# A change to a kernel

A Trainium2 kernel in raw Bass. Each change is traced through the code before it is run; then its result is given, and at the end why.

## The inputs

From the reference program:

~~~python
kernel_name = 'mk_cond_resid_d1_seqx_r2_c23976'
_drawn_inputs = setup_inputs
def setup_inputs(seed: int=0):
    np.random.seed(seed)
    _w = jnp.asarray
    def _rec_inputs():
        import jax
        import jax.numpy as jnp
        _rk = jax.random.key(seed)
        x = -0.0003929 + 0.9999 * jax.random.normal(jax.random.fold_in(_rk, 1), (8, 512, 512), jnp.float32)
        _lenS = 512 - jax.random.randint(jax.random.fold_in(_rk, 7), (8,), 0, max(1, 512 // 4) + 1, jnp.int32)
        _lenS2 = 512 - jax.random.randint(jax.random.fold_in(_rk, 8), (8,), 0, max(1, 512 // 4) + 1, jnp.int32)
        itok_B_0_2 = jax.random.randint(jax.random.fold_in(_rk, 11), (8,), 0, 3, jnp.int32)
        return (x, itok_B_0_2)
    x, itok_B_0_2 = _rec_inputs()
    def _L0_cond_setup():
        import jax, jax.numpy as jnp
        import numpy as np
        D_MODEL = 512
        D_FF = 2048
        N_EXPERTS = 5
        BATCH = 8
        SEQ = 1024
        def _gated_ffn(x, wi0, wi1, wo):
            g = jax.nn.gelu(x @ wi0, approximate=True)
            l = x @ wi1
            return g * l @ wo
        key = jax.random.key(seed)
        ks = jax.random.split(key, 12)
        s = 0.02
        inp = {'hidden_states': jax.random.normal(ks[0], (BATCH, SEQ, D_MODEL), jnp.float32), 'type_label': jax.random.randint(ks[1], (BATCH,), 0, N_EXPERTS, jnp.int32), 'Wi0': jax.random.normal(ks[2], (N_EXPERTS, D_MODEL, D_FF), jnp.float32) * s, 'Wi1': jax.random.normal(ks[3], (N_EXPERTS, D_MODEL, D_FF), jnp.float32) * s, 'Wo': jax.random.normal(ks[4], (N_EXPERTS, D_FF, D_MODEL), jnp.float32) * s, 'sWi0': jax.random.normal(ks[5], (D_MODEL, D_FF), jnp.float32) * s, 'sWi1': jax.random.normal(ks[6], (D_MODEL, D_FF), jnp.float32) * s, 'sWo': jax.random.normal(ks[7], (D_FF, D_MODEL), jnp.float32) * s, 'g0': jax.random.normal(ks[8], (2 * D_MODEL, D_MODEL), jnp.float32) * s, 'g1': jax.random.normal(ks[9], (D_MODEL, 2), jnp.float32) * s}
        return inp
    _L0_cond_all = _L0_cond_setup()
    _L0_cond_in = {k: v for k, v in _L0_cond_all.items() if k in ('Wi0', 'Wi1', 'Wo', 'sWi0', 'sWi1', 'sWo', 'g0', 'g1')}
    del _L0_cond_all
    return {'x': x, 'itok_B_0_2': itok_B_0_2, 'L0_cond_Wi0': _L0_cond_in['Wi0'], 'L0_cond_Wi1': _L0_cond_in['Wi1'], 'L0_cond_Wo': _L0_cond_in['Wo'], 'L0_cond_sWi0': _L0_cond_in['sWi0'], 'L0_cond_sWi1': _L0_cond_in['sWi1'], 'L0_cond_sWo': _L0_cond_in['sWo'], 'L0_cond_g0': _L0_cond_in['g0'], 'L0_cond_g1': _L0_cond_in['g1']}
def setup_inputs(seed=0):
    import zlib
    import numpy as np
    out = dict(_drawn_inputs(seed))
    spreads = {}
    factors = {'L0_cond_g0': 8.0, 'L0_cond_g1': 8.0}
    for name, (base, spread) in spreads.items():
        noise = np.random.default_rng([zlib.crc32(name.encode()), seed]).standard_normal(out[name].shape)
        drawn = base * np.exp(spread * noise) if base else spread * noise
        out[name] = jnp.asarray(drawn.astype(out[name].dtype))
    for name, factor in factors.items():
        out[name] = (out[name] * factor).astype(out[name].dtype)
    return out
~~~

## The kernel

This version passes the check below. Parts that the changes do not touch are left out, as marked.

~~~python
from contextlib import ExitStack
import concourse.bass as bass
from concourse import mybir
F32 = mybir.dt.float32
F32R = mybir.dt.float32r
I32 = mybir.dt.int32
ALU = mybir.AluOpType
ACT = mybir.ActivationFunctionType
AX = mybir.AxisListType
RADD = bass.bass_isa.ReduceOp.add
P = 128
HALF = 256
IDLE_MATMULS = 20
HI, LO = 0, 1
EXPERT, SHARED = 0, 1
GATE, LIN = 0, 1
P5, P1, P6, P2, P7, P3, P4 = range(7)
PRODUCTS = 7
# ... lines 19 to 21 left out
STEPS = 8
PAIR_STEPS = 3 * STEPS
PAIR_TURNS = 4 * STEPS
# ... lines 25 to 43 left out
def gelus(t):
    pair, q = divmod(t, PAIR_TURNS)
    wide = min(max(q - WIDE0, 0), 2 * STEPS)
    return 3 * (pair * PAIR_STEPS + q - wide + (wide + 1) // 2)
def products(t):
    pair, q = divmod(t, PAIR_TURNS)
    wide = min(max(q - WIDE0, 0), 2 * STEPS)
    return 3 * (pair * PAIR_STEPS + q - wide + wide // 2)
def a_splits(m, g):
    return 5 if m == 0 else m * 3 + (g + 4)
def x_splits(b, g):
    return 8 if b == 0 else b * 3 + (g + 6)
def build(nc, x_cols, x_rows, labels, experts, shared, g0_rows, g1_rows, out):
    BATCH, _, KC, TOK = x_cols.shape
    N_EXPERTS, CHUNKS, _, CHUNK_W = experts.shape
    D = KC * P
    MC = TOK // P
    WI = 2 * D
    NC = g0_rows.shape[1]
    PAIRS = BATCH // 2
    N_STEPS = PAIRS * PAIR_STEPS
    N_TURNS = PAIRS * PAIR_TURNS
    PAIR_ADDS = 2 * STEPS * MC
    assert CHUNK_W == WI + D and KC == 4 and MC == 4 and TOK == 2 * HALF and CHUNKS == 2 * STEPS and BATCH % 2 == 0
    with ExitStack() as ctx:
        def sb(name, shape, dt=F32):
            return ctx.enter_context(nc.sbuf_tensor(name, shape, dt))
        def sem(name):
            return ctx.enter_context(nc.semaphore(name))
        a_src = [sb(f"a_src{s}", [P, PRODUCTS, 2, 2, P]) for s in range(2)]
        a_op = [sb(f"a{p}", [P, PRODUCTS, 2, 2, P], F32R) for p in "hl"]
        raw_wo = sb("raw_wo", [P, 2, D])
        wo = [[sb(f"wo{s}{p}", [P, 2, D], F32R) for p in "hl"] for s in range(2)]
# ... lines 77 to 80 left out
        p5 = sb("p5", [P, 2, HALF])
        hs = [sb(f"hid{p}", [P, 2, 2, TOK], F32R) for p in "hl"]
        s_out = sb("s_out", [P, 2, MC, D])
        g0_sb = sb("g0_sb", [P, NC, D])
        g1_sb = sb("g1_sb", [P, 2, NC])
        gate_row = sb("gate_row", [P, 2, D])
        gate_sum = sb("gate_sum", [P, 2, NC])
        logit_prod = sb("logit_prod", [P, 2, NC])
# ... lines 89 to 95 left out
        gate_w = sb("gate_w", [P, 2])
        idle = sb("idle", [P, D], mybir.dt.bfloat16)
        labels_sb = sb("labels_sb", [1, BATCH], I32)
        x_res = g0_sb
        gate_prod = lin[:, 0, :, :].rearrange("p f t -> p (f t)")
# ... lines 101 to 107 stand in the diff
        ps_pv = ctx.enter_context(nc.psum_tensor("ps_pv", [P, 2, 512], F32))
        ps_p5, ps_v = ps_pv[:, 0, :], ps_pv[:, 1, :]
        ps_c11 = bank("ps_c11")
        ps_c21 = bank("ps_c21")
        ps_outs = ctx.enter_context(nc.psum_tensor("ps_outs", [P, MC, 512], F32))
        ps_out = [ps_outs[:, m, :] for m in range(MC)]
        def halves(ps):
# ... lines 115 to 120 stand in the diff
        x_loaded = sem("x_loaded")
        labels_loaded = sem("labels_loaded")
        gate_weights_loaded = sem("gate_weights_loaded")
        x_res_loaded = sem("x_res_loaded")
        last_rows_loaded = sem("last_rows_loaded")
# ... lines 126 to 130 left out
        a_ready = sem("a_ready")
        x_hi_done = sem("x_hi_done")
        x_ready = sem("x_ready")
        wo_hi_done = sem("wo_hi_done")
        wo_ready = sem("wo_ready")
        direct_done = sem("direct_done")
        p_done = [sem(f"p_done{i}") for i in range(PRODUCTS)]
        p1_copied = sem("p1_copied")
        p5_saved = sem("p5_saved")
        v_copied = sem("v_copied")
# ... lines 141 to 143 left out
        gelu_done = sem("gelu_done")
        product_done = sem("product_done")
        hid_hi_done = sem("hid_hi_done")
        hid_ready = sem("hid_ready")
# ... lines 148 to 150 left out
        row_spread = sem("row_spread")
        gate_prod_done = sem("gate_prod_done")
# ... lines 153 to 171 left out
        A_PLACE = {(0, 0): P1, (0, 1): P2, (1, 0): P7, (1, 1): P4}
        B_PLACE = {(0, 0): P1, (0, 1): P7, (1, 0): P2, (1, 1): P3}
        @block.sync
        def _(sp):
            label = {}
            def read_label(b):
                label[b] = sp.value_load(labels_sb[0:1, bass.ds(b, 1)], min_val=0, max_val=N_EXPERTS - 1)
            def chunk(n, i):
                pair, q = divmod(n, PAIR_STEPS)
                c = 2 * (q % STEPS) + i
                if is_wide(n):
                    return shared[c]
                return experts[bass.ds(label[2 * pair + (1 if q >= STEPS else 0)], 1), c].rearrange("e p w -> (e p) w")
            def load_a(n, i, j, done):
                sp.dma_start(a_src[n % 2][:, A_PLACE[i, j], :, :, :],
# ... lines 187 to 194 stand in the diff
            def load_gate(net):
                sp.dma_start(g0_sb[:, :, :], g0_rows[:, :, net, :]).then_inc(gate_weights_loaded, 16)
            def load_rows(b):
                sp.dma_start(x_res[:, :, :], x_rows[bass.ds(b, 1)].rearrange("b p m d -> (b p) m d")
                             ).then_inc(x_res_loaded, 16)
            def load_last_rows():
                sp.wait_ge(x_ready, x_splits(BATCH - 1, 2))
                for to, (m0, m1) in zip(last_rows, LAST_ROWS):
                    sp.dma_start(to, x_rows[BATCH - 1][:, m0:m1, :]).then_inc(last_rows_loaded, 16)
            def store(b):
                sp.dma_start(out[bass.ds(b, 1)].rearrange("b p m d -> (b p) m d"), s_out[:, b % 2, :, :]
                             ).then_inc(out_stored, 16)
            def first_loads():
                sp.dma_start(labels_sb[:, :], labels).then_inc(labels_loaded, 16)
                load_b(x_cols[0], 0, 0, first_b[B_PLACE[0, 0]])
                load_b(x_cols[0], 1, 0, first_b[B_PLACE[1, 0]])
                sp.wait_ge(labels_loaded, 16)
# ... lines 212 to 223 left out
                load_wo(0)
# ... lines 225 to 228 left out
            def next_a(n):
                if n + 2 < N_STEPS:
                    done = w_loaded[n % 2]
                    sp.wait_ge(a_ready, a_splits(n, 0))
                    load_a(n + 2, 0, 0, done)
                    load_a(n + 2, 0, 1, done)
                    sp.wait_ge(a_ready, a_splits(n, 1))
                    load_a(n + 2, 1, 0, done)
# ... lines 237 to 243 stand in the diff
                last = b == BATCH - 1
                if b == 0:
                    first_loads()
                elif b % 2 == 1 and not last:
                    read_label(b + 1)
                for c in range(STEPS):
                    next_a(n0 + c)
                    if c == 1 and b > 0:
                        sp.wait_ge(gate_prod_done, (b - 1) * 2 * NC + NC)
                        load_gate(EXPERT)
# ... lines 254 to 259 stand in the diff
                    if c == 3 and b == 0:
                        sp.dma_start(g1_sb[:, :, :], g1_rows).then_inc(gate_weights_loaded, 16)
                        load_gate(SHARED)
                    if c == 5:
                        if b == 0:
                            sp.wait_ge(x_ready, x_splits(0, 2))
                        else:
                            sp.wait_ge(mixed, b * 2)
                        if not last:
                            next_x(b + 1)
                        if b > 0:
                            store(b - 1)
# ... lines 272 to 278 stand in the diff
                for c in range(STEPS):
                    next_a(n0 + c)
                    next_wo(n0 + c)
            schedule(expert_pass, shared_pass)
            for m in range(MC):
                sp.wait_ge(last_mixed, m + 1)
                sp.dma_start(out[BATCH - 1, :, m, :], s_out[:, 1, m, :]).then_inc(out_stored, 16)
            sp.wait_ge(out_stored, 16 * (BATCH - 1 + MC))
        @block.tensor
        def _(pe):
            def product(i, j, h, ps, start):
                for a in (GATE, LIN):
                    for k in range(2):
                        for q, (ap, xp) in enumerate(PASSES):
                            mm = nc.tensor.matmul(ps[:, a * HALF:(a + 1) * HALF], a_op[ap][:, i, a, k, :],
                                                  x_op[xp][:, j, k, h, :],
                                                  start=(start and a == 0 and k == 0 and q == 0),
                                                  stop=(a == 1 and k == 1 and q == 2), skip_group_check=True)
                return mm
# ... lines 298 to 313 left out
            def direct(i, j, ps, start, order, columns=(GATE, LIN)):
                for q, (ap, xp, ready) in enumerate(order):
                    for done, count in ready:
                        pe.wait_ge(done, count)
# ... lines 318 to 324 left out
            def first_step():
# ... lines 326 to 328 left out
                direct(P2, P2, ps_c11, False, [(HI, HI, [(a_hi_done, 3), (x_hi_done, 2)]), (HI, LO, [(x_ready, 2)]),
                                               (LO, HI, [(a_ready, 3)])]).then_inc(direct_done, 1)
# ... lines 331 to 337 left out
                product(P4, P3, 0, ps_out[1], False).then_inc(direct_done, 1)
            def c11_taken(t):
                if is_gate(t):
                    pe.wait_ge(gelu_done, gelus(t) + 1)
                else:
                    pe.wait_ge(product_done, products(t) + 1)
            def expert_tile(m, b, n):
                c = n % STEPS
                start = c == 0
                if c == 0 and b == BATCH - 1:
                    pe.wait_ge(negative_copied, m + 1)
                    start = False
                elif c == 0 and b % 2 == 1:
                    pe.wait_ge(added, (b // 2 + 1) * PAIR_ADDS - MC + (m + 1))
                elif c == 0 and b > 0:
                    pe.wait_ge(out_copied, (b - 1) * MC + (m + 1))
                down(m, n % 2, start, c == STEPS - 1, hidden_of[0]).then_inc(down_done, 1)
# ... lines 355 to 361 left out
            def expert_step(n, c, b):
                t = first_turn(n)
                h = b % 2
                def operands(i):
                    if i in (P1, P7, P4):
                        pe.wait_ge(a_ready, 6 if n == 1 and i == P1 else a_splits(n, (P1, P7, P4).index(i)))
                    if n == 1 and i == P6:
                        pe.wait_ge(a_ready, a_splits(1, 0))
                    if n > 1 and c == 0 and i == P1:
                        pe.wait_ge(x_ready, x_splits(b, 2))
                    if n == 1 and i in (P5, P6, P7, P4):
                        pe.wait_ge(x_ready, {P5: 5, P6: 6, P7: 7, P4: 8}[i])
                operands(P1)
                c11_taken(t - 1)
                product(P1, P1, h, ps_c11, True).then_inc(p_done[P1], 1)
                operands(P5)
                if n > 1:
                    pe.wait_ge(c12_done, t - 1)
                product(P5, P5, h, ps_p5, True).then_inc(p_done[P5], 1)
# ... lines 381 to 388 stand in the diff
                product(P7, P7, h, ps_v, False).then_inc(p_done[P7], 1)
                product(P3, P3, h, ps_p5, False).then_inc(p_done[P3], 1)
                pe.wait_ge(hid_ready, n)
                pe.wait_ge(wo_ready, n)
# ... lines 393 to 396 left out
                else:
                    if n == 1:
                        pe.wait_ge(product_done, 2)
                    of = b - 1 if c == 0 else b
                    for m in range(MC):
                        expert_tile(m, of, n - 1)
                operands(P4)
                pe.wait_ge(u_copied, t)
                product(P4, P4, h, ps_c21, False).then_inc(p_done[P4], 1)
            def shared_turn(n, c, b, a):
                t = first_turn(n) + a
                if a == GATE:
                    pe.wait_ge(a_ready, a_splits(n, 0))
# ... lines 410 to 412 left out
                wide_product(P1, a, ps_c11[:, :], True).then_inc(p_done[P1], 1)
                pe.wait_ge(c12_done, t - 1)
                wide_product(P5, a, ps_p5, True).then_inc(p_done[P5], 1)
                pe.wait_ge(p1_copied, t)
                wide_product(P6, a, ps_v, False).then_inc(p_done[P6], 1)
                wide_product(P2, a, ps_c11[:, :], False).then_inc(p_done[P2], 1)
                if a == GATE:
                    pe.wait_ge(a_ready, a_splits(n, 1))
                pe.wait_ge(v_copied, t)
                wide_product(P7, a, ps_v, False).then_inc(p_done[P7], 1)
                wide_product(P3, a, ps_p5, False).then_inc(p_done[P3], 1)
                if a == (GATE if c > 0 else LIN):
                    pe.wait_ge(hid_ready, n)
                    pe.wait_ge(wo_ready, n)
                for m in range(MC):
                    if c > 0:
                        shared_tile(m, a, b, n - 1)
                    elif a == LIN:
                        expert_tile(m, b, n - 1)
                if a == GATE:
                    pe.wait_ge(a_ready, a_splits(n, 2))
# ... lines 434 to 440 stand in the diff
                    shared_turn(n0 + c, c, b, GATE)
                    shared_turn(n0 + c, c, b, LIN)
            pe.wait_ge(idle_ready, 1)
            for i in range(IDLE_MATMULS):
                nc.tensor.matmul(ps_v, idle[:, 0:P], idle[:, :], start=True, stop=True)
# ... lines 446 to 463 stand in the diff
            for m in range(2, MC):
                expert_tile(m, b, n - 1)
            pe.wait_ge(hid_ready, N_STEPS + 2)
            for m in range(2, MC):
                down(m, 1, False, True, last_hs).then_inc(last_down_done, 1)
        @block.scalar
        def _(sc):
            def a_hi(m, g):
                if m == 1:
                    sc.wait_ge(direct_done, 4)
                else:
                    sc.wait_ge(p_done[LAST_OF[g]], last_turn(m - 1))
                sc.wait_ge(sums_done, m * 3 - (1 if g == 0 else 0))
                i, j = GROUPS[g]
                nc.scalar.copy(a_op[HI][:, i:j, :, :, :], a_src[m % 2][:, i:j, :, :, :]).then_inc(a_hi_done, 1)
            def x_hi(b, g, t):
                if t > 0:
                    sc.wait_ge(p_done[P4], t)
                sc.wait_ge(x_sums_done, b * 4 + (3 if g == 0 else 4))
                i, j = GROUPS[g]
                nc.scalar.copy(x_op[HI][:, i:j, :, b % 2, :], x_src[:, i:j, :, :]).then_inc(x_hi_done, 1)
            def first_a_hi(i):
                sc.wait_ge(first_a[i], 16)
                nc.scalar.copy(a_op[HI][:, i, :, :, :], a_src[0][:, i, :, :, :]).then_inc(a_hi_done, 1)
            def second_a_hi(i):
                sc.wait_ge(direct_done, 2)
                sc.wait_ge(sums_done, i // 2 + 1)
                nc.scalar.copy(a_op[HI][:, i:i + 2, :, :, :], a_src[1][:, i:i + 2, :, :, :]).then_inc(a_hi_done, 1)
            def first_x_hi(i):
                if i in first_b:
# ... lines 494 to 503 stand in the diff
                    sc.wait_ge(down_done, downs(down_turn(n - 1)))
                if is_wide(n):
                    nc.scalar.copy(hs[HI][:, :, :, :], act[:, :, :, :]).then_inc(hid_hi_done, 1)
                else:
# ... lines 508 to 514 stand in the diff
            def c21_gelu(t):
                if is_lin(t):
                    return
                if t > 0:
                    sc.wait_ge(p_done[P4], t)
                if is_gate(t):
                    gelu(act[:, :, 1, 0:HALF], halves(ps_c21[:, :]))
                else:
                    gelu(act[:, GATE, 1, 0:HALF], ps_c21[:, 0:HALF])
            def c21_taken(t):
                if is_gate(t):
                    sc.wait_ge(gelu_done, gelus(t) + 3)
                else:
                    sc.wait_ge(product_done, products(t) + 3)
# ... lines 529 to 545 stand in the diff
            def negative(m):
                sc.wait_ge(added, PAIRS * PAIR_ADDS - MC + (m + 1))
                nc.scalar.activation(ps_out[m], s_out[:, 1, m, :], ACT.Copy, scale=-1.0).then_inc(negative_copied, 1)
            def copies_out(b, t):
                sc.wait_ge(x_ready, x_splits(b + 1, 2))
                for m in range(MC):
                    copy_out(m, b, t)
            def first_step():
                sc.wait_ge(idle_ready, 1)
                nc.scalar.activation(exp_warm[:, :], idle[:, 0:1], ACT.Gelu_apprx_tanh)
                for i in (P1, P2):
                    first_x_hi(i)
                for a in (GATE, LIN):
                    sc.wait_ge(first_a11[a], 16)
                    nc.scalar.copy(a_op[HI][:, P1, a, :, :], a_src[0][:, P1, a, :, :]).then_inc(a_hi_done, 1)
# ... lines 561 to 567 left out
                for i, done in ((P5, 1), (P6, 2)):
                    sc.wait_ge(x_sums_done, done)
# ... lines 570 to 575 left out
            def copy_p1(t):
                sc.wait_ge(p_done[P1], t)
                if t > 1:
                    sc.wait_ge(c22_done, t - 1)
                    sc.wait_ge(c12_done, t - 1)
                nc.scalar.copy(ps_v, ps_c11[:, :]).then_inc(p1_copied, 1)
            def save_p5(t):
                sc.wait_ge(p_done[P5], t)
                nc.scalar.copy(p5[:, :, :], halves(ps_p5)).then_inc(p5_saved, 1)
            def copy_v(t):
                sc.wait_ge(p_done[P6], t)
                sc.wait_ge(p5_saved, t)
                nc.scalar.copy(ps_p5, ps_v).then_inc(v_copied, 1)
            def copy_u(t):
                sc.wait_ge(p_done[P7], t)
                c21_taken(t - 1)
# ... lines 592 to 603 stand in the diff
                    sc.wait_ge(x_sums_done, 4)
                    nc.scalar.copy(x_op[HI][:, P7, :, 0, :], x_src[:, P7, :, :]).then_inc(x_hi_done, 1)
                    save_p5(t)
                else:
                    hid_hi(n - 1)
                    save_p5(t)
                copy_v(t)
                if n == 1:
                    hid_hi(0)
# ... lines 613 to 621 stand in the diff
                if new_x and c == STEPS - 1:
                    x_hi(b + 1, 1, t0)
                    x_hi(b + 1, 2, t0)
                sc.wait_ge(p_done[P2], t)
                if is_wide(n - 1):
                    sc.wait_ge(hid_ready, n)
                gelu(act[:, GATE, 0, 0:HALF], ps_c11[:, 0:HALF])
                copy_u(t)
                a_hi(n + 1, 0)
                sc.wait_ge(c22_done, t)
                sc.wait_ge(c12_done, t)
                gelu(act[:, GATE, :, HALF:TOK], act[:, GATE, :, HALF:TOK])
                if new_x and c == STEPS - 2:
# ... lines 635 to 641 left out
            def shared_gate(n, c, b):
# ... lines 643 to 649 left out
                sc.wait_ge(p_done[P2], t)
                sc.wait_ge(hid_ready, n)
# ... lines 652 to 685 left out
        def _(dve):
            def lo(to, of, hi, done):
                nc.vector.tensor_tensor(to, of, hi.bitcast(F32), ALU.subtract).then_inc(done, 1)
            def weight_sums(m, i):
# ... lines 690 to 694 left out
                if i == 0:
                    dve.wait_ge(w_loaded[s], (m + 1) // 2 * 64)
                    nc.vector.tensor_tensor(at(P5), at(P7), at(P4), ALU.add).then_inc(sums_done, 1)
# ... lines 698 to 701 left out
                else:
                    dve.wait_ge(sums_done, m * 3 - 1)
                    nc.vector.tensor_tensor(at(P3), at(P2), at(P6), ALU.subtract).then_inc(sums_done, 1)
            def a_lo(m, g):
                dve.wait_ge(a_hi_done, a_splits(m, g))
                i, j = GROUPS[g]
                lo(a_op[LO][:, i:j, :, :, :], a_src[m % 2][:, i:j, :, :, :], a_op[HI][:, i:j, :, :, :], a_ready)
            def x_lo(b, g):
# ... lines 710 to 712 left out
                lo(x_op[LO][:, i:j, :, h, :], x_src[:, i:j, :, :], x_op[HI][:, i:j, :, h, :], x_ready)
            def first_a_lo(i, count):
                dve.wait_ge(a_hi_done, count)
                lo(a_op[LO][:, i, :, :, :], a_src[0][:, i, :, :, :], a_op[HI][:, i, :, :, :], a_ready)
            def second_a_lo(i, count):
                dve.wait_ge(a_hi_done, count)
                lo(a_op[LO][:, i:i + 2, :, :, :], a_src[1][:, i:i + 2, :, :, :], a_op[HI][:, i:i + 2, :, :, :],
                   a_ready)
            def first_x_lo(i, count):
                dve.wait_ge(x_hi_done, count)
                lo(x_op[LO][:, i, :, 0, :], x_src[:, i, :, :], x_op[HI][:, i, :, 0, :], x_ready)
            def difference(i, one, other):
                nc.vector.tensor_tensor(x_src[:, i, :, :], x_src[:, one, :, :], x_src[:, other, :, :], ALU.subtract
# ... lines 726 to 732 stand in the diff
                    lo(hs[LO][:, :, :, :], act[:, :, :, :], hs[HI][:, :, :, :], hid_ready)
                else:
                    lo(hs[LO][:, 0, :, :], act[:, LIN, :, :], hs[HI][:, 0, :, :], hid_ready)
            def last_hid_lo(t0, t1, count):
                dve.wait_ge(hid_hi_done, count)
                lo(last_hs[LO][:, :, t0:t1], act[:, LIN, :, t0:t1], last_hs[HI][:, :, t0:t1], hid_ready)
            def c11_product(t):
                if is_lin(t):
                    dve.wait_ge(gelu_done, gelus(t - 1) + 1)
                    dve.wait_ge(p_done[P2], t)
                    nc.vector.tensor_tensor(act[:, :, 0, 0:HALF], act[:, :, 0, 0:HALF], halves(ps_c11[:, :]), ALU.mult
                                            ).then_inc(product_done, 1)
                else:
                    dve.wait_ge(gelu_done, gelus(t) + 1)
                    nc.vector.tensor_tensor(act[:, LIN, 0, 0:HALF], act[:, GATE, 0, 0:HALF], ps_c11[:, HALF:2 * HALF],
                                            ALU.mult).then_inc(product_done, 1)
            def c21_product(t):
                if is_gate(t):
                    return
                if is_lin(t):
                    dve.wait_ge(gelu_done, gelus(t))
                    dve.wait_ge(p_done[P4], t)
                    nc.vector.tensor_tensor(act[:, :, 1, 0:HALF], act[:, :, 1, 0:HALF], halves(ps_c21[:, :]), ALU.mult
                                            ).then_inc(product_done, 1)
                else:
                    dve.wait_ge(gelu_done, gelus(t) + 3)
                    nc.vector.tensor_tensor(act[:, LIN, 1, 0:HALF], act[:, GATE, 1, 0:HALF], ps_c21[:, HALF:2 * HALF],
                                            ALU.mult).then_inc(product_done, 1)
            def rows_and_shared():
                dve.wait_ge(last_rows_loaded, 32)
                dve.wait_ge(added, PAIRS * PAIR_ADDS)
                for rows, (m0, m1) in zip(last_rows, LAST_ROWS):
                    nc.vector.tensor_tensor(rows, rows, s_out[:, 1, m0:m1, :], ALU.add).then_inc(rows_added, 1)
            def last_row():
                dve.wait_ge(last_down_done, 1)
                nc.vector.tensor_tensor(e_out[0:1, 0, :], ps_outs[0:1, 0, :], s_out[0:1, 1, 0, :], ALU.add
                                        ).then_inc(out_copied, 1)
            def c22(t, to):
                dve.wait_ge(u_copied, t)
                dve.wait_ge(p5_saved, t)
                nc.vector.tensor_tensor(to, halves(ps_v), p5[:, :, :], ALU.add).then_inc(c22_done, 1)
            def c12(t, to):
                dve.wait_ge(p_done[P3], t)
                nc.vector.tensor_tensor(to, halves(ps_p5), p5[:, :, :], ALU.add).then_inc(c12_done, 1)
            def add_tile(m, h, b, n, t, skip):
# ... lines 778 to 783 left out
                else:
                    dve.wait_ge(added, b // 2 * PAIR_ADDS + (n % STEPS * 2 + h - 2) * MC + (m + 1))
                    nc.vector.tensor_tensor(to, to, ps_out[m], ALU.add).then_inc(added, 1)
            def first_step():
# ... lines 788 to 801 left out
                first_x_lo(P5, 5)
                first_x_lo(P6, 6)
                dve.wait_ge(x_sums_done, 2)
                difference(P4, P2, P6)
                weight_sums(1, 0)
                weight_sums(1, 1)
                second_a_lo(P5, 6)
                second_a_lo(P6, 7)
                dve.wait_ge(gelu_done, 2)
                nc.vector.tensor_tensor(act[:, LIN, :, HALF:TOK], act[:, GATE, :, HALF:TOK], ps_outs[:, 0:2, HALF:2 * HALF],
                                        ALU.mult).then_inc(product_done, 1)
                weight_sums(1, 2)
                difference(P7, P3, P7)
            def last_step(n):
# ... lines 816 to 844 stand in the diff
                    return
                t = first_turn(n)
                new_x = b < BATCH - 1
                after_shared = b % 2 == 1 and c == 0
# ... lines 849 to 863 left out
                dve.wait_ge(hid_ready, n)
# ... lines 865 to 873 left out
                dve.wait_ge(gelu_done, gelus(t) + 2)
                nc.vector.tensor_tensor(act[:, LIN, :, HALF:TOK], act[:, LIN, :, HALF:TOK], act[:, GATE, :, HALF:TOK],
                                        ALU.mult).then_inc(product_done, 1)
                if new_x and c == STEPS - 2:
# ... lines 878 to 883 left out
            def between(b, c):
                if b > 0:
                    if c == 1:
                        gate_half(b - 1, 0)
                    if c == 2:
                        gate_half(b - 1, 1)
# ... lines 890 to 895 stand in the diff
                    if c == 5:
                        combine_expert(b - 1)
                if c == STEPS - 2 and b == BATCH - 1:
                    gate_half(b, 0)
                if c == STEPS - 1 and b < BATCH - 1:
                    x_lo(b + 1, 1)
                    x_lo(b + 1, 2)
            def shared_gate(n, c, b):
# ... lines 904 to 910 left out
                dve.wait_ge(hid_ready, n)
# ... lines 912 to 917 left out
            def shared_lin(n, c, b):
                t = last_turn(n)
                c11_product(t)
                dve.wait_ge(product_done, products(t) + 1)
# ... lines 922 to 925 left out
                dve.wait_ge(gelu_done, gelus(t - 1) + 2)
                nc.vector.tensor_tensor(act[:, :, :, HALF:TOK], act[:, :, :, HALF:TOK], lin[:, :, :, :], ALU.mult
                                        ).then_inc(product_done, 1)
                a_lo(n + 1, 0)
                if c > 0:
                    for m in range(MC):
                        add_tile(m, 1, b, n - 1, t, 0)
                a_lo(n + 1, 1)
            def gate_half(b, i):
# ... lines 935 to 945 stand in the diff
                    nc.vector.scalar_tensor_tensor(logit_prod[:, c, :], gate_sum[:, 1, :], 0.0, g1_sb[:, c, :],
                                                   ALU.max, ALU.mult, accum_out=logit_part[:, c:c + 1]
                                                   ).then_inc(logits_part_done, 1)
            def shift_logits(b):
                dve.wait_ge(logits_done, b + 1)
                nc.vector.tensor_reduce(minus_max[:, :], logits[:, :], AX.X, ALU.max, negate=True).then_inc(max_done, 1)
            def gate_weights(b):
# ... lines 953 to 955 left out
                nc.vector.tensor_scalar(gate_w[:, :], gate_exp[:, :], gate_inv[:, 0:1], None, ALU.mult
# ... lines 957 to 964 left out
            def combine_expert(b):
                dve.wait_ge(mixed, b * 2 + 1)
                dve.wait_ge(out_copied, (b + 1) * MC)
                nc.vector.scalar_tensor_tensor(s_out[:, b % 2, :, :], e_out[:, :, :], gate_w[:, EXPERT:EXPERT + 1],
                                               s_out[:, b % 2, :, :], ALU.mult, ALU.add).then_inc(mixed, 1)
            def expert_pass(b, n0):
                for c in range(1 if b == 0 else 0, STEPS):
                    expert_step(n0 + c, c, b)
            def shared_pass(b, n0):
                for c in range(STEPS):
                    shared_gate(n0 + c, c, b)
                    shared_lin(n0 + c, c, b)
            nc.vector.memset(idle[:, :], 0.0).then_inc(idle_ready, 1)
# ... lines 978 to 987 stand in the diff
            dve.wait_ge(rows_added, 2)
            tiles = [last_rows[0][:, m, :] for m in range(PRODUCTS - MC)] + [last_rows[1][:, 0, :]]
            for m in range(MC):
                dve.wait_ge(last_down_done, m + 1)
                nc.vector.scalar_tensor_tensor(s_out[:, 1, m, :], ps_out[m], gate_w[:, EXPERT:EXPERT + 1], tiles[m],
                                               ALU.mult, ALU.add).then_inc(last_mixed, 1)
        @block.gpsimd
        def _(pool):
# ... lines 996 to 998 left out
            def moving_sums(b):
                pool.wait_ge(x_loaded, b * 64)
                difference(P5, P7, P1)
# ... lines 1002 to 1006 left out
            def spread_shared(b):
                pool.wait_ge(added, (b // 2 + 1) * PAIR_ADDS - 2 * MC + b % 2 * MC + 1)
                nc.gpsimd.partition_broadcast(gate_row[:, 0, :], s_out[0:1, b % 2, 0, :]).then_inc(row_spread, 1)
            def spread_expert(b):
                pool.wait_ge(out_copied, b * MC + 1)
                nc.gpsimd.partition_broadcast(gate_row[:, 1, :], e_out[0:1, 0, :]).then_inc(row_spread, 1)
# ... lines 1013 to 1025 left out
def kernel(x, itok_B_0_2, L0_cond_Wi0, L0_cond_Wi1, L0_cond_Wo, L0_cond_sWi0, L0_cond_sWi1, L0_cond_sWo,
# ... lines 1027 to 1032 left out
    BATCH, TOK, D = x.shape
    E, _, F = L0_cond_Wi0.shape
    KC, MC, CHUNKS, NC = D // P, TOK // P, F // P, D // P
# ... lines 1036 to 1058 left out
~~~

## The check

Each version is built for the chip and then run in the instruction-level simulator with its race detector on. The run must end, and the outputs must be finite and agree with the reference within bounds. A version can fail by a data race, a semaphore race, a deadlock, NaN or inf, wrong values, a read of memory that it has not written, or a refusal by the build. The simulator fills memory that was never written with NaN and refuses most reads of bytes that still belong to an earlier tile.

## Change 1, to the kernel above

~~~diff
--- before.py
+++ after.py
@@ -101,7 +101,10 @@
         last_rows = [x_src[:, MC:PRODUCTS, :, :].rearrange("p m k t -> p m (k t)"),
                      lin[:, 1:2, :, :].rearrange("p m f t -> p m (f t)")]
         LAST_ROWS = [(0, PRODUCTS - MC), (PRODUCTS - MC, MC)]
-        last_hs = [t[:, 0:2, :, :, :].rearrange("p f a k t -> p f (a k t)") for t in a_op]
+        last_hs = [t[:, P6:P2 + 1, :, :, :].rearrange("p f a k t -> p f (a k t)") for t in a_op]
+        last_wo = a_src[0][:, P5:P1 + 1, :, :, :].rearrange("p f a k t -> p f (a k t)")
+        def wo_source(n):
+            return last_wo if n == PAIRS * PAIR_STEPS - 1 else raw_wo
         e_out = x_src[:, 0:MC, :, :].rearrange("p m k t -> p m (k t)")
         def bank(name):
             return ctx.enter_context(nc.psum_tensor(name, [P, 512], F32))
@@ -115,6 +118,7 @@
             return ps.rearrange("p (a t) -> p a t", a=2)
         w_loaded = [sem(f"w_loaded{s}") for s in range(2)]
         wo_loaded = sem("wo_loaded")
+        last_wo_loaded = sem("last_wo_loaded")
         first_a = {i: sem(f"first_a{i}") for i in (P7, P2, P4)}
         first_a11 = [sem(f"first_a11_{a}") for a in (GATE, LIN)]
         first_b = {i: sem(f"first_b{i}") for i in (P1, P7, P2, P3)}
@@ -187,8 +191,9 @@
                              chunk(n, i)[:, 0:WI].rearrange("p (a k f) -> p a k f", a=2, k=KC)
                              [:, :, 2 * j:2 * j + 2, :]).then_inc(done, 16)
             def load_wo(n):
+                done = last_wo_loaded if n == N_STEPS - 1 else wo_loaded
                 for f in range(2):
-                    sp.dma_start(raw_wo[:, f, :], chunk(n, f)[:, WI:CHUNK_W]).then_inc(wo_loaded, 16)
+                    sp.dma_start(wo_source(n)[:, f, :], chunk(n, f)[:, WI:CHUNK_W]).then_inc(done, 16)
             def load_b(cols, j, k, done):
                 sp.dma_start(x_src[:, B_PLACE[j, k], :, :], cols[:, 2 * j:2 * j + 2, k * HALF:(k + 1) * HALF]
                              ).then_inc(done, 16)
@@ -237,7 +242,10 @@
                     sp.wait_ge(a_ready, a_splits(n, 2))
                     load_a(n + 2, 1, 1, done)
             def next_wo(n):
-                if n + 1 < N_STEPS:
+                if n + 1 == N_STEPS - 1:
+                    sp.wait_ge(a_ready, a_splits(n, 2))
+                    load_wo(n + 1)
+                elif n + 1 < N_STEPS:
                     sp.wait_ge(wo_ready, n + 1)
                     load_wo(n + 1)
             def expert_pass(b, n0):
@@ -254,6 +262,8 @@
                     if c == 2 and b > 0:
                         sp.wait_ge(gate_prod_done, b * 2 * NC)
                         load_rows(b - 1)
+                        if last:
+                            load_last_rows()
                     if c == 4 and b > 0:
                         sp.wait_ge(mixed, b * 2 - 1)
                         load_gate(SHARED)
@@ -272,7 +282,6 @@
                     if c == 6 and last:
                         sp.wait_ge(gate_prod_done, b * 2 * NC + NC)
                         load_gate(EXPERT)
-                        load_last_rows()
                     next_wo(n0 + c)
             def shared_pass(b, n0):
                 read_label(b + 1)
@@ -381,8 +390,6 @@
                 operands(P6)
                 pe.wait_ge(p1_copied, t)
                 product(P6, P6, h, ps_v, False).then_inc(p_done[P6], 1)
-                if n == N_STEPS - 1:
-                    return
                 product(P2, P2, h, ps_c11, False).then_inc(p_done[P2], 1)
                 operands(P7)
                 pe.wait_ge(v_copied, t)
@@ -434,7 +441,7 @@
                 pe.wait_ge(u_copied, t)
                 wide_product(P4, a, ps_c21[:, :], False).then_inc(p_done[P4], 1)
             def expert_pass(b, n0):
-                for c in range(1 if b == 0 else 0, STEPS):
+                for c in range(1 if b == 0 else 0, STEPS - (1 if b == BATCH - 1 else 0)):
                     expert_step(n0 + c, c, b)
             def shared_pass(b, n0):
                 for c in range(STEPS):
@@ -446,18 +453,26 @@
             first_step()
             schedule(expert_pass, shared_pass)
             n, t, b = N_STEPS - 1, N_TURNS - 1, BATCH - 1
+            pe.wait_ge(a_ready, a_splits(n, 0))
+            c11_taken(t - 1)
+            product(P1, P1, 1, ps_c11, True).then_inc(p_done[P1], 1)
             pe.wait_ge(a_ready, a_splits(n, 2))
             pe.wait_ge(product_done, products(t))
             product(P4, P4, 1, ps_c21, True).then_inc(p_done[P4], 1)
+            pe.wait_ge(p1_copied, t)
+            product(P6, P6, 1, ps_v, False).then_inc(p_done[P6], 1)
+            product(P2, P2, 1, ps_c11, False).then_inc(p_done[P2], 1)
+            pe.wait_ge(a_ready, a_splits(n, 1))
             pe.wait_ge(v_copied, t)
             product(P7, P7, 1, ps_v, False).then_inc(p_done[P7], 1)
-            product(P2, P2, 1, ps_c11, False).then_inc(p_done[P2], 1)
-            product(P3, P3, 1, ps_p5, False).then_inc(p_done[P3], 1)
+            pe.wait_ge(product_done, products(t) + 1)
+            product(P5, P5, 1, ps_c11, True).then_inc(p_done[P5], 1)
             pe.wait_ge(hid_ready, n)
+            expert_tile(0, b, n - 1)
             pe.wait_ge(wo_ready, N_STEPS)
-            expert_tile(0, b, n - 1)
             pe.wait_ge(hid_ready, N_STEPS)
             down(0, 1, False, True, last_hs).then_inc(last_down_done, 1)
+            product(P3, P3, 1, ps_p5, False).then_inc(p_done[P3], 1)
             expert_tile(1, b, n - 1)
             pe.wait_ge(hid_ready, N_STEPS + 1)
             down(1, 1, False, True, last_hs).then_inc(last_down_done, 1)
@@ -494,10 +509,13 @@
                     sc.wait_ge(first_b[i], 16)
                 nc.scalar.copy(x_op[HI][:, i, :, 0, :], x_src[:, i, :, :]).then_inc(x_hi_done, 1)
             def wo_hi(n):
-                sc.wait_ge(wo_loaded, n * 32 + 32)
+                if n == N_STEPS - 1:
+                    sc.wait_ge(last_wo_loaded, 32)
+                else:
+                    sc.wait_ge(wo_loaded, n * 32 + 32)
                 if n > 1:
                     sc.wait_ge(down_done, downs(down_turn(n - 2)))
-                nc.scalar.copy(wo[n % 2][HI][:, :, :], raw_wo[:, :, :]).then_inc(wo_hi_done, 1)
+                nc.scalar.copy(wo[n % 2][HI][:, :, :], wo_source(n)[:, :, :]).then_inc(wo_hi_done, 1)
             def hid_hi(n):
                 sc.wait_ge(product_done, products(last_turn(n) + 1))
                 if n > 0:
@@ -508,7 +526,7 @@
                     nc.scalar.copy(hs[HI][:, 0, :, :], act[:, LIN, :, :]).then_inc(hid_hi_done, 1)
             def last_hid_hi(t0, t1):
                 sc.wait_ge(product_done, products(N_TURNS) - (1 if t1 <= HALF else 0))
-                sc.wait_ge(p_done[P5], N_TURNS - 1)
+                sc.wait_ge(p_done[P2], N_TURNS - 1)
                 nc.scalar.copy(last_hs[HI][:, :, t0:t1], act[:, LIN, :, t0:t1]).then_inc(hid_hi_done, 1)
             def gelu(to, of):
                 nc.scalar.activation(to, of, ACT.Gelu_apprx_tanh).then_inc(gelu_done, 1)
@@ -529,17 +547,25 @@
             def copy_out(m, b, t):
                 sc.wait_ge(down_done, downs(t) - MC + (m + 1))
                 nc.scalar.copy(e_out[:, m, :], ps_out[m]).then_inc(out_copied, 1)
-            def last_gelus(n, t):
+            def last_step(n, t):
+                c21_gelu(t - 1)
+                a_hi(n, 2)
+                copy_p1(t)
+                hid_hi(n - 1)
                 wo_hi(n)
+                sc.wait_ge(p_done[P6], t)
+                nc.scalar.copy(ps_p5, ps_v).then_inc(v_copied, 1)
                 sc.wait_ge(p_done[P4], t)
                 sc.wait_ge(hid_ready, n)
                 nc.scalar.copy(act[:, :, 1, 0:HALF], halves(ps_c21[:, :])).then_inc(p4_copied, 1)
+                sc.wait_ge(p_done[P2], t)
+                gelu(act[:, GATE, 0, 0:HALF], ps_c11[:, 0:HALF])
                 sc.wait_ge(c21_summed, 1)
                 gelu(act[:, GATE, 1, 0:HALF], act[:, GATE, 1, 0:HALF])
-                sc.wait_ge(p_done[P2], t)
-                gelu(act[:, GATE, 0, 0:HALF], ps_c11[:, 0:HALF])
                 last_hid_hi(0, P)
                 last_hid_hi(P, HALF)
+                sc.wait_ge(p_done[P5], t)
+                nc.scalar.copy(p5[:, :, :], halves(ps_c11[:, :])).then_inc(p5_saved, 1)
                 sc.wait_ge(c22_done, t)
                 sc.wait_ge(c12_done, t)
                 gelu(act[:, GATE, :, HALF:TOK], act[:, GATE, :, HALF:TOK])
@@ -592,12 +618,12 @@
                 nc.scalar.copy(ps_c21[:, :], ps_v).then_inc(u_copied, 1)
             def expert_step(n, c, b):
                 t = first_turn(n)
-                very_last = n == N_STEPS - 1
+                if n == N_STEPS - 1:
+                    last_step(n, t)
+                    return
                 new_x = b < BATCH - 1
                 t0 = t - c - 1
                 c21_gelu(t - 1)
-                if very_last:
-                    a_hi(n, 2)
                 copy_p1(t)
                 if n == 1:
                     a_hi(1, 1)
@@ -613,9 +639,6 @@
                 if b == BATCH - 1 and c == 1:
                     for m in range(MC):
                         negative(m)
-                if very_last:
-                    last_gelus(n, t)
-                    return
                 a_hi(n, 2)
                 if n == 1:
                     first_x_hi(P4)
@@ -726,7 +749,7 @@
                                         ).then_inc(x_sums_done, 1)
             def wo_lo(n):
                 dve.wait_ge(wo_hi_done, n + 1)
-                lo(wo[n % 2][LO][:, :, :], raw_wo[:, :, :], wo[n % 2][HI][:, :, :], wo_ready)
+                lo(wo[n % 2][LO][:, :, :], wo_source(n)[:, :, :], wo[n % 2][HI][:, :, :], wo_ready)
             def hid_lo(n):
                 dve.wait_ge(hid_hi_done, n + 1)
                 if is_wide(n):
@@ -816,29 +839,27 @@
                 t = N_TURNS - 1
                 c21_product(t - 1)
                 a_lo(n, 2)
-                rows_and_shared()
                 hid_lo(n - 1)
                 wo_lo(n)
+                dve.wait_ge(hid_ready, n)
+                dve.wait_ge(gelu_done, gelus(t) + 1)
+                nc.vector.tensor_tensor(act[:, LIN, 0, 0:HALF], act[:, GATE, 0, 0:HALF], ps_c11[:, HALF:2 * HALF], ALU.mult
+                                        ).then_inc(product_done, 1)
                 dve.wait_ge(p4_copied, 1)
                 dve.wait_ge(p_done[P7], t)
                 for a in (GATE, LIN):
                     to = act[:, a, 1, 0:HALF]
                     nc.vector.tensor_tensor(to, to, ps_v[:, a * HALF:(a + 1) * HALF], ALU.add).then_inc(c21_summed, 1)
                 dve.wait_ge(c21_summed, 2)
-                dve.wait_ge(gelu_done, gelus(t) + 1)
+                dve.wait_ge(gelu_done, gelus(t) + 2)
                 to = act[:, LIN, 1, 0:HALF]
                 nc.vector.tensor_tensor(to, to, act[:, GATE, 1, 0:HALF], ALU.mult).then_inc(product_done, 1)
+                last_hid_lo(0, P, N_STEPS)
+                last_hid_lo(P, HALF, N_STEPS + 1)
                 dve.wait_ge(p5_saved, t)
                 nc.vector.tensor_tensor(act[:, :, 1, HALF:TOK], halves(ps_v), p5[:, :, :], ALU.add).then_inc(c22_done, 1)
-                dve.wait_ge(gelu_done, gelus(t) + 2)
-                nc.vector.tensor_tensor(act[:, LIN, 0, 0:HALF], act[:, GATE, 0, 0:HALF], ps_c11[:, HALF:2 * HALF], ALU.mult
-                                        ).then_inc(product_done, 1)
-                last_hid_lo(0, P, N_STEPS)
+                last_row()
                 c12(t, act[:, :, 0, HALF:TOK])
-                last_hid_lo(P, HALF, N_STEPS + 1)
-                dve.wait_ge(gelu_done, gelus(t) + 3)
-                nc.vector.tensor_tensor(act[:, LIN, :, HALF:TOK], act[:, LIN, :, HALF:TOK], act[:, GATE, :, HALF:TOK],
-                                        ALU.mult).then_inc(product_done, 1)
             def expert_step(n, c, b):
                 if n == N_STEPS - 1:
                     last_step(n)
@@ -890,6 +911,8 @@
                         gate_logits(b - 1)
                     if c == 3:
                         shift_logits(b - 1)
+                        if b == BATCH - 1:
+                            rows_and_shared()
                     if c == 4:
                         gate_weights(b - 1)
                         combine_shared(b - 1)
@@ -935,11 +958,13 @@
                 dve.wait_ge(gate_weights_loaded, (b * 2 + i + 2) * 16)
                 dve.wait_ge(row_spread, b * 2 + (i + 1))
                 for c in range(NC):
-                    if i or c:
-                        dve.wait_ge(gate_prod_done, b * (2 * NC) + (i * NC + c))
-                    nc.vector.tensor_tensor_reduce(gate_prod, g0_sb[:, c, :], gate_row[:, i, :],
-                                                   1.0, gate_sum[:, 0, c:c + 1] if i else 0.0, ALU.mult, ALU.add,
-                                                   gate_sum[:, i, c:c + 1]).then_inc(gate_prod_done, 1)
+                    gate_sum_of(b, i, c)
+            def gate_sum_of(b, i, c):
+                if i or c:
+                    dve.wait_ge(gate_prod_done, b * (2 * NC) + (i * NC + c))
+                nc.vector.tensor_tensor_reduce(gate_prod, g0_sb[:, c, :], gate_row[:, i, :],
+                                               1.0, gate_sum[:, 0, c:c + 1] if i else 0.0, ALU.mult, ALU.add,
+                                               gate_sum[:, i, c:c + 1]).then_inc(gate_prod_done, 1)
             def gate_logits(b):
                 dve.wait_ge(gate_prod_done, b * (2 * NC) + 2 * NC)
                 for c in range(2):
@@ -978,10 +1003,16 @@
             first_step()
             schedule(expert_pass, shared_pass)
             last = BATCH - 1
-            last_row()
+            dve.wait_ge(gate_weights_loaded, last * 32 + 48)
+            dve.wait_ge(row_spread, BATCH * 2)
+            gate_sum_of(last, 1, 0)
+            dve.wait_ge(gelu_done, gelus(N_TURNS - 1) + 3)
+            nc.vector.tensor_tensor(act[:, LIN, :, HALF:TOK], act[:, LIN, :, HALF:TOK], act[:, GATE, :, HALF:TOK], ALU.mult
+                                    ).then_inc(product_done, 1)
+            for c in range(1, NC):
+                gate_sum_of(last, 1, c)
+            gate_logits(last)
             last_hid_lo(HALF, TOK, N_STEPS + 2)
-            gate_half(last, 1)
-            gate_logits(last)
             shift_logits(last)
             gate_weights(last)
             dve.wait_ge(weight_step, BATCH * 2)
~~~

### Trace

**1. The hunks.**
- `last_hs` moves to `a_op` slots P6, P2 (2, 3). New `last_wo` is `a_src[0]` slots P5, P1 (0, 1). New semaphore `last_wo_loaded`.
- SP: `load_wo(95)` goes to `last_wo`, gated by `a_ready`. `load_last_rows` moves from c == 6 to c == 2 of the last pass.
- PE: `expert_pass` of b = 7 stops at c = 6. Step 95 is written out as P1, P4, P6, P2, P7, P5 (into `ps_c11`), tile 0, down 0, P3.
- ACT: `wo_hi` has a new source and semaphore. `last_hid_hi` waits on `p_done[P2]`. `last_step` replaces `last_gelus`.
- DVE: `wo_lo` source, reordered `last_step`, `rows_and_shared` at c == 3, `last_row` earlier, `gate_sum_of` split out, and the last product moved into the tail.

**2. Constants.** N_STEPS = 96, N_TURNS = 128, and the last step is n = 95, t = 127. `a_splits(94,2)` = 288; `a_splits(95,0..2)` = 289, 290, 291. Each slot holds 2·2·128 = 512 floats, so `last_wo` is [P,2,512], which matches `chunk(n, f)[:, WI:CHUNK_W]` with D = 512.

**3. Can the load into `a_src[0]` hit a live reader?** Even steps use `a_src[0]`; the last is 94. SP waits for `a_ready` 288, the last low split of step 94. Each `a_lo` waits for `a_hi_done`, so the ACT reads come before it. `next_a` loads nothing for n + 2 = 96. Two DMAs of 16 give `last_wo_loaded` 32, the value that ACT awaits. `wo_lo(95)` waits for `wo_hi_done` 96. Step 95's operands come from `a_src[1]`. No conflict.

**4. Is `last_hs` free when written?** Slots 2 and 3 are read by P6 and P2 of turn 127. `last_hid_hi` waits `p_done[P2]` ≥ 127. PE issues P6 before P2, and the Trainium skill's TensorE page says matmuls complete in program order. P7, P5 and P3 read slots 4, 0 and 5. The low half is written after `hid_hi_done`. Closed.

**5. Early rows.** The destinations are `x_src` slots 4 to 6 and `lin[:,1]`. SP waits `x_ready` ≥ `x_splits(7,2)` = 29, the final x split, and before it `gate_prod_done` ≥ 56, reached by `gate_half(6,1)` at c == 2. Does a reader of `lin[:,1]` remain? The last shared product increments `product_done`; ACT's `hid_hi(87)` waits for it and `hid_lo(87)` waits for ACT, all before gate work at c == 2. `gate_prod` is `lin[:,0]` only, and `e_out` is slots 0 to 3. Disjoint.

**6. `rows_and_shared` at c == 3.** It waits `last_rows_loaded` 32 and `added` 4·64 = 256. The shared tiles of pair 3 are added by the opening of this expert pass. `s_out[:,1]` then stays raw until the final `scalar_tensor_tensor`: `negative` and `spread_shared` only read it, and `combine_*(6)` touches `s_out[:,0]`. Could DVE block SP? SP issues the rows after step-90 events (`a_splits(90,2)`, gate 56), none of which needs DVE's step 91. No cycle.

**7. PE, start of step 95.** P1 follows `a_ready` 289 and `c11_taken(126)`. P4 with start=True in `ps_c21` waits `product_done` = `products(127)`, the count made by `c21_product(126)`, which follows the ACT gelu of that bank. P4 awaits `a_ready` 291; ACT's `a_hi(95,2)` now stands before `copy_p1`, so it does not need turn 127. `copy_p1` waits `c22_done` and `c12_done` 126, so `ps_v`, `ps_p5` and `p5` are all released. P6 waits `p1_copied` 127, and P2 follows in order.

**8. P5 in `ps_c11`.** Who still reads that bank? `copy_p1` ended before P6. The gelu reads columns 0:256 and the DVE product reads 256:512 after `gelu_done` `gelus(t)+1`. PE waits `product_done` `products(t)+1`, which is exactly that DVE product and carries the gelu with it. Closed. ACT copies P5 to `p5` after `p_done[P5]` 127.

**9. Seeding of `ps_p5`.** No P5 runs there now. ACT writes it from `ps_v` after P6, and P3 adds with start=False. Are the bits set? Turn 126's P5 and P3 wrote all 512 columns, and the PSUM page says ACT writes do not change the bits. So P3 accumulates, and `c12` gives P1+P6+P3+P5. `ps_v` becomes P1+P6+P7, used for c21 with P4 and for c22 with P5. The algebra is unchanged.

**10. Counts.** DVE products: c11 (+1), c21 (+2), right half (+3). ACT gelus: c11, c21, right half, matching waits +1, +2, +3. `last_hid_hi(0,P)` waits `products(128)-1` = +2, so both left parts are ready. `hid_hi_done` goes 95, 96, 97, 98 and `hid_ready` likewise; PE awaits 95, 96, 97, 98. `c21_summed` 1 and 2 agree.

**11. Cycle hunt.** DVE's `last_row` waits `last_down_done` 1. PE's down 0 needs `wo_ready` 96 and `hid_ready` 96, both produced earlier on DVE, plus P5, whose wait (+1) is also earlier. ACT's P5 copy needs only `p_done[P5]`. P3 follows down 0 without a wait, then `c12`, then the last gelu. DVE's tail waits `gate_weights_loaded` 272 and `row_spread` 16; pool's `spread_expert(7)` needs `out_copied` 29, given by `last_row`. `gate_sum_of(7,1,0)` waits 60, met by `gate_half(7,0)`. No cycle.

**12. Tile 0 before `wo_ready` 96.** `expert_tile(0, b, 94)` reads `wo[0]`, written by `wo_lo(94)` (`wo_ready` 95). Of `hid_ready` 95 and `wo_ready` 96, PE now waits only for `hid_ready` 95 beforehand. The last `wo_lo` stands in `last_step` after `hid_lo(n - 1)`; the position of `wo_lo(94)` is in left-out lines, but the same pattern puts it in step 94, ahead of `hid_lo(94)`. The skill calls the VectorE queue strict FIFO, so a later completion on DVE covers it for another engine's read, if the detector accepts that order. This is the remaining doubt.

**13. `last_row` banks.** It reads bank 0 of `ps_outs` while PE writes `ps_p5` or banks 1 to 3. `e_out` row 0 was last read by `combine_expert(6)` at c == 5. Free.

**14. Weighing.** No certain fault was found. The riskiest new access is tile 0's read of `wo[0]`, closed by `pe.wait_ge(hid_ready, n)` through DVE's in-order queue. Next is P5 over `ps_c11`, closed by `pe.wait_ge(product_done, products(t) + 1)`. The forecast is that the version passes; a race on `wo[0]` would be the likeliest failure.

Verdict before the run: it passes the check (chance of passing: 80 in 100).

### Result

The version passed the check. It also gave the right result on a Trainium2 chip.

## Why change 1 passed

A near version failed with a semaphore race:

~~~text
SemaphoreRace: Activation (I-19127) waits for semaphore $102 wo_loaded >= 3040, which can be met by SP (I-2697) (incremented it to 3024), SP (I-2702) (incremented it to 3040) and also by SP (I-2710) (incremented it to 3056), SP (I-2715) (incremented it to 3072): on hardware the wait may pass after either.
~~~

From that version to this one:

~~~diff
--- before.py
+++ after.py
@@ -119,4 +119,5 @@
         w_loaded = [sem(f"w_loaded{s}") for s in range(2)]
         wo_loaded = sem("wo_loaded")
+        last_wo_loaded = sem("last_wo_loaded")
         first_a = {i: sem(f"first_a{i}") for i in (P7, P2, P4)}
         first_a11 = [sem(f"first_a11_{a}") for a in (GATE, LIN)]
@@ -191,6 +192,7 @@
                              [:, :, 2 * j:2 * j + 2, :]).then_inc(done, 16)
             def load_wo(n):
+                done = last_wo_loaded if n == N_STEPS - 1 else wo_loaded
                 for f in range(2):
-                    sp.dma_start(wo_source(n)[:, f, :], chunk(n, f)[:, WI:CHUNK_W]).then_inc(wo_loaded, 16)
+                    sp.dma_start(wo_source(n)[:, f, :], chunk(n, f)[:, WI:CHUNK_W]).then_inc(done, 16)
             def load_b(cols, j, k, done):
                 sp.dma_start(x_src[:, B_PLACE[j, k], :, :], cols[:, 2 * j:2 * j + 2, k * HALF:(k + 1) * HALF]
@@ -508,5 +510,8 @@
                 nc.scalar.copy(x_op[HI][:, i, :, 0, :], x_src[:, i, :, :]).then_inc(x_hi_done, 1)
             def wo_hi(n):
-                sc.wait_ge(wo_loaded, n * 32 + 32)
+                if n == N_STEPS - 1:
+                    sc.wait_ge(last_wo_loaded, 32)
+                else:
+                    sc.wait_ge(wo_loaded, n * 32 + 32)
                 if n > 1:
                     sc.wait_ge(down_done, downs(down_turn(n - 2)))
~~~

The riskiest change is in `next_wo`. Before it, every `load_wo(n + 1)` followed `sp.wait_ge(wo_ready, n + 1)`. That count comes from `wo_lo(n)`, which follows `wo_hi(n)` and so follows its wait on `wo_loaded`. Now `load_wo(95)` waits for `a_ready` 288 in its place, which shows neither that `wo_hi(94)` has passed its wait nor that step 94's two loads have made their increments. The separate buffer `last_wo` keeps the data safe, but not the count.

The near version also incremented `wo_loaded` for step 95. `wo_hi(94)` waits for 94·32 + 32 = 3040. Step 94's two loads give 3024 and 3040 (I-2697, I-2702), and step 95's give 3056 and 3072 (I-2710, I-2715). The message says that either pair can meet the wait.

The rule comes from the message. The Trainium skill's DMA page gives the mechanism: early engine completions of a later DMA can fill the count for an earlier one, so each in-flight slot needs its own semaphore.

Here `done = last_wo_loaded if n == N_STEPS - 1 else wo_loaded` ends `wo_loaded` at 3040. `sc.wait_ge(last_wo_loaded, 32)` sees only step 95's two `load_wo` DMAs. Loads up to step 94 keep the `wo_ready` wait. The near version on a chip: not run.

The trace in hindsight. The forecast was right. Step 3 decided the main place: the load of `last_wo` follows `a_ready` 288, and two increments of 16 make `last_wo_loaded` 32. It closed the reuse of the bytes but never asked what a shared `wo_loaded` would do to `wo_hi(94)`'s wait for 3040, so the real risk was only half closed.

The recounts of 288, 29, 56, 256, 272, 60 and 29 hold.

Step 12 rested on left-out lines for the place of `wo_lo(94)`. The simulator pass settles for the checker that tile 0's read of `wo[0]` is ordered; the chip run gave right results but proves no ordering. Step 6 also relied on partly unprinted adds.

To carry over. When a DMA load is moved ahead of the wait that used to follow its predecessor's consumer, check the completion semaphore as well as the buffer: an unfinished wait for the earlier load must not be reachable by the later load's increments, unless these are ordered after the increments that the wait counts.
